# A change to a kernel

A Trainium2 kernel in Tile. Each change is traced through the code before it is run; then its result is given, and at the end why.

## The inputs

From the reference program:

~~~python
kernel_name = 'mk_conv_seq_d2_conv_nhwc64_547b87'
~~~

The reference program's inputs, by name, type and shape:

~~~text
x: float32 [8, 32, 32, 64]
L0_conv_W_curv: float32 [64, 64]
L0_conv_b_curv: float32 [64]
L0_conv_fn_gamma: float32 [64]
L0_conv_fn_beta: float32 [64]
L0_conv_W_det: float32 [64, 64]
L0_conv_b_det: float32 [64]
L0_conv_dw1: float32 [3, 3, 1, 64]
L0_conv_dw2: float32 [3, 3, 1, 64]
L0_conv_bn_gamma: float32 [64]
L0_conv_bn_beta: float32 [64]
L0_conv_W_coeff: float32 [128, 4]
L0_conv_b_coeff: float32 [4]
L0_conv_generators: float32 [4, 64, 64]
L0_conv_W_geo: float32 [384, 64]
L0_conv_b_geo: float32 [64]
L0_conv_W_hol: float32 [3, 64]
L0_conv_b_hol: float32 [64]
L0_conv_W_gate: float32 [64, 64]
L0_conv_b_gate: float32 [64]
L0_conv_layer_scale: float32 [64]
L1_conv_W_curv: float32 [64, 64]
L1_conv_b_curv: float32 [64]
L1_conv_fn_gamma: float32 [64]
L1_conv_fn_beta: float32 [64]
L1_conv_W_det: float32 [64, 64]
L1_conv_b_det: float32 [64]
L1_conv_dw1: float32 [3, 3, 1, 64]
L1_conv_dw2: float32 [3, 3, 1, 64]
L1_conv_bn_gamma: float32 [64]
L1_conv_bn_beta: float32 [64]
L1_conv_W_coeff: float32 [128, 4]
L1_conv_b_coeff: float32 [4]
L1_conv_generators: float32 [4, 64, 64]
L1_conv_W_geo: float32 [384, 64]
L1_conv_b_geo: float32 [64]
L1_conv_W_hol: float32 [3, 64]
L1_conv_b_hol: float32 [64]
L1_conv_W_gate: float32 [64, 64]
L1_conv_b_gate: float32 [64]
L1_conv_layer_scale: float32 [64]
~~~

## The kernel

This version passes the check below. Parts that the changes do not touch are left out, as marked.

~~~python
from contextlib import ExitStack, contextmanager
from itertools import islice
import concourse.bass as bass
import concourse.tile as tile
from concourse import mybir
from concourse._compat import with_exitstack
F32 = mybir.dt.float32
AF = mybir.ActivationFunctionType
ALU = mybir.AluOpType
B, HH, WW, D = 8, 32, 32, 64
S = HH * WW
NB = B // 2
CH = 512
G = 4
SHIFTS = (1, 2, 4)
EPS = 1e-6
P = 128
NW = 341
O1, O2, O3, O4 = 1, 5, 21, 85
VW = NW + 16
MT = ((0, 85), (85, 128), (213, 128))
N_R, N_S, N_F = 85, 149, 213
M_GEO, M_GEOR, M_GN, M_GT, M_END = 6, 12, 15, 19, 23
NRAW = M_END * 64 + 8
B_CURV, B_DET, B_R, B_GATE, B_GEO, B_G, B_END = 0, 1, 2, 5, 6, 10, 14
(V_BCURV, V_GAMMA, V_BETA, V_BDET, V_BR, V_BNG, V_BNB, V_BGEO, V_BHOL, V_BGATE, V_LS, V_WH0) = (
    0, 1, 2, 3, 4, 7, 8, 9, 10, 11, 12, 13)
V_DW1, V_DW2, V_END = 14, 23, 32
C_ID, C_CEN, C_SEL, C_MV, C_MC, C_IDH, C_END = 0, 128, 256, 768, 770, 772, 804
K_MV, K_MC, K_IDH, K_END = 256, 258, 260, 292
SMALL = 8
PAIRS = (3,)
ORDER = """
load:0 words:0 prep:0 stat:0 norm:0 coef:0 geo:0 cv1:0 cv2:0 v0:0 u0:0 u1:0 u2:0 u3:0 tr0:0 v1:0 tr1:0 gram:0 addg:0 fin:0 load:1 stat:1 norm:1 coef:1 geo:1 cv1:1 cv2:1 v0:1 u0:1 u1:1 u2:1 u3:1 tr0:1 v1:1 tr1:1 gram:1 addg:1 fin:1 load:2 stat:2 norm:2 coef:2 geo:2 cv1:2 cv2:2 v0:2 u0:2 u1:2 u2:2 u3:2 tr0:2 v1:2 tr1:2 gram:2 addg:2 fin:2 load:3 stat:3 norm:3 coef:3 geo:3 v0:3 u0:3 u1:3 u2:3 tr0:3 v1:3 tr1:3 gram:3 addg:3 stat:4 norm:4 coef:4 geo:4 cv1:4 cv2:4 u3:3 fin:3 v0:4 u0:4 u1:4 u2:4 u3:4 tr0:4 v1:4 tr1:4 fin:4 stat:5 norm:5 coef:5 geo:5 cv1:5 cv2:5 v0:5 u0:5 u1:5 u2:5 u3:5 tr0:5 v1:5 tr1:5 fin:5 stat:6 norm:6 coef:6 geo:6 cv1:6 cv2:6 v0:6 u0:6 u1:6 u2:6 u3:6 tr0:6 v1:6 tr1:6 fin:6 stat:7 norm:7 coef:7 geo:7 cv1:7 cv2:7 v0:7 u0:7 u1:7 u2:7 u3:7 tr0:7 v1:7 tr1:7 fin:7
"""
class Plan:
    SIGNAL = 0.08
    TABLES = (AF.Tanh, AF.Sqrt)
    class Group:
        pass
    class Engine:
        def __init__(self, plan, name, real):
            self.plan, self.name, self.real = plan, name, real
        def __getattr__(self, op):
            def issue(*args, **kwargs):
                self.plan.add(self.name, op, getattr(self.real, op), args, kwargs)
            return issue
    def __init__(self, tc):
        self.tc = tc
        self.groups = []
        self.open, self.depth = None, 0
        self.access = {}
        self.tags = {}
        self.stage, self.stages = None, {None: []}
    def engine(self, name, real):
        return Plan.Engine(self, name, real)
    def tile(self, pool, shape, tag, name, bufs):
        t = pool.tile(shape, F32, tag=tag, name=name, bufs=bufs)
        self.tags[t.tensor.name] = (tag, bufs)
        return t
    @contextmanager
    def together(self):
        self.depth += 1
        if self.depth == 1:
            self.open = [None]
        yield
        self.depth -= 1
        if self.depth == 0:
            self.open = None
    @staticmethod
    def extent(ap):
# ... lines 72 to 78 left out
        row, col = divmod(ap.offset % dims[0][0], pitch)
        rows = row + 1 + sum(st * (c - 1) // pitch for st, c in dims[1:] if st % pitch == 0)
        span = sum(st * (c - 1) for st, c in dims[1:] if st % pitch)
        if col + span < pitch:
            cols = col + span + 1
        else:
            rows += (col + span) // pitch
            col, cols = 0, pitch
        p = ap.start_partition()
        return ap.tensor.name, p, p + ap.shape[0], row, rows, col, cols, n
    def add(self, engine, op, call, args, kwargs):
        aps = [a for a in list(args) + list(kwargs.values()) if isinstance(a, bass.AP)]
        outs = [args[0]] + [kwargs[k] for k in ("accum_out",) if k in kwargs]
        if self.open is not None and self.open[0] is not None:
            g = self.open[0]
        else:
            g = Plan.Group()
            g.engine, g.calls, g.after, g.order, g.opens, g.users = engine, [], set(), set(), [], []
            g.dma = op == "dma_start"
            g.index = len(self.groups)
            self.groups.append(g)
            self.stages.setdefault(self.stage, []).append(g)
            if self.open is not None:
                self.open[0] = g
        assert g.engine == engine
        g.calls.append((op, call, args, kwargs))
        for a in aps:
            write = any(a is o for o in outs)
            name, *box, _ = self.extent(a)
            seen = self.access.setdefault(name, [])
            if name in self.tags and not seen:
                g.opens.append(name)
            bank = a.space == bass.MemoryType.PSUM
            for i, (h, other, w) in enumerate(seen):
                if h is g:
                    continue
                touch = (write or w) and all(
                    box[d] < other[d + 1] and other[d] < box[d + 1] for d in range(0, 6, 2)
                )
                if touch or (bank and h.engine != engine) or (i == 0 and name in self.tags):
                    (g.order if h.engine == engine and not h.dma and not g.dma else g.after).add(h)
            seen.append((g, box, write))
    def cost(self, g):
        total = transfer = 0.0
        free, begin = {}, -0.03
        for op, _, args, kwargs in g.calls:
            aps = [a for a in list(args) + list(kwargs.values()) if isinstance(a, bass.AP)]
            n = max(self.extent(a)[7] for a in aps)
            if g.dma:
                total += 1.2 if g.engine == "pool" else 0.65
                _, p0, p1, *_, n = self.extent(args[0])
                transfer += (p1 - p0) * n * 4 / (150e3 if "accum_op" in kwargs else 180e3)
            elif g.engine == "pe":
                _, p0, p1, *_, n = self.extent(args[0])
                _, k0, k1, *_ = self.extent(args[1])
                rows = range(k0 // 32, (k1 + 31) // 32) if k1 - k0 <= 64 else range(4)
                cols = range(p0 // 32, (p1 + 31) // 32) if p1 - p0 <= 64 else range(4)
                tiles = [(r, c) for r in rows for c in cols]
                begin = max([begin + 0.055] + [free.get(t, 0.0) for t in tiles])
                k = max(k1 - k0, p1 - p0)
                rate = n / 595 + 0.2 if k <= 32 else n / 620 * (1.12 if k <= 64 or p1 - p0 <= 64 else 1.1) + 0.03
                end = begin + max(rate, 0.12 + (p1 - p0) / 1280)
                free.update((t, end) for t in tiles)
                total = max(total, end)
            elif g.engine == "dve":
                moving = [a for a in aps if self.extent(a)[7] > 1]
                if op == "reciprocal":
                    total += 0.1 + n * 6.5e-3
                elif len(moving) < 3 and all(a.space != bass.MemoryType.PSUM for a in moving):
                    total += 0.14 + n * 0.52e-3
                else:
                    total += 0.14 + n * 1.06e-3
            elif g.engine == "act":
                total += 0.2 + n * 0.833e-3
                g.table = args[2] if op == "activation" and args[2] in self.TABLES else None
            else:
                total += 0.1 + n * (0.5e-3 if op == "memset" else 2.3e-3)
        return total, transfer
    def schedule(self):
        for g in self.groups:
            g.cost, g.transfer = self.cost(g)
            for h in g.after | g.order:
                h.users.append(g)
        sequence = list(self.stages[None])
        left = {stage: iter(groups) for stage, groups in self.stages.items()}
        for word in ORDER.split():
            stage, _, count = word.partition("/")
            sequence += islice(left[stage], int(count) if count else None)
        assert len(sequence) == len(self.groups), "the list leaves something out"
        waiting, free, users, of = {}, {}, {}, {}
        for i, g in enumerate(sequence):
            g.place, g.left = i, len(g.after) + len(g.order)
            for name in g.opens:
                tag, bufs = self.tags[name]
                waiting.setdefault(tag, []).append(name)
                free.setdefault(tag, [0.0] * bufs)
        for name in self.tags:
            users[name] = {id(x[0]) for x in self.access.get(name, ())}
            for i in users[name]:
                of.setdefault(i, []).append(name)
        busy, until = {}, {}
        table = None
        wire = 0.0
        ready = [g for g in self.groups if g.left == 0]
        while ready:
            best = None
            for g in ready:
                t = max([busy.get(g.engine, 0.0)] + [h.end + self.SIGNAL for h in g.after])
                t = max([t] + [h.start if g.engine == "pe" else h.end for h in g.order])
                if best is not None and t > best[0][0]:
                    continue
                need = {}
                for name in g.opens:
                    tag = self.tags[name][0]
                    k = need.get(tag, 0)
                    if waiting[tag][k] != name or k >= len(free[tag]):
                        t = None
                        break
                    t = max(t, free[tag][k])
                    need[tag] = k + 1
                if t is not None and (best is None or (t, g.place) < best[0]):
                    best = ((t, g.place), g)
            assert best is not None, "no buffer comes free"
            (t, _), g = best
            g.start = t
            g.end = t + g.cost
            if g.engine == "act" and not g.dma and g.table not in (None, table):
                table = g.table
                g.end += 1.3
            busy[g.engine] = g.end
            if g.dma:
                wire = max(wire, g.end) + g.transfer
                g.end = wire + 1.9
            elif g.engine == "pe":
                g.end += 0.15
            for name in g.opens:
                tag = self.tags[name][0]
                waiting[tag].pop(0)
                free[tag].pop(0)
            for name in of.get(id(g), ()):
                until[name] = max(until.get(name, 0.0), g.end)
                users[name].discard(id(g))
                if not users[name]:
                    tag = self.tags[name][0]
                    free[tag] = sorted(free[tag] + [until[name] + self.SIGNAL])
            ready.remove(g)
            for u in g.users:
                u.left -= 1
                if u.left == 0:
                    ready.append(u)
        self.span = max(g.end for g in self.groups)
    def issue(self):
        self.schedule()
        for g in sorted(self.groups, key=lambda g: (g.start, g.place)):
            for _, call, args, kwargs in g.calls:
                self.tc.keep_in_program_order(call(*args, **kwargs))
@with_exitstack
def conv_seq_kernel(ctx: ExitStack, tc: tile.TileContext, x, consts, packs, vecs, whols, bcoefs, out):
    nc = tc.nc
    plan = Plan(tc)
# ... lines 239 to 242 left out
    keep = ctx.enter_context(tc.tile_pool(name="keep", bufs=1))
    lay = ctx.enter_context(tc.tile_pool(name="lay", bufs=2))
    work = ctx.enter_context(tc.tile_pool(name="work", bufs=2))
    dram = ctx.enter_context(tc.tile_pool(name="dram", bufs=2, space=bass.MemoryType.DRAM))
    ps = ctx.enter_context(tc.tile_pool(name="ps", bufs=8, space=bass.MemoryType.PSUM))
    counter = [0]
    def name(s):
        counter[0] += 1
        return f"{s}_{counter[0]}"
    def bank(s="ps"):
        return plan.tile(ps, [P, CH], "ps", name(s), 8)
    def small(s):
        return plan.tile(work, [P, CH], "small", name(s), SMALL)
    def wide(s):
        return plan.tile(work, [P, G, CH], "wide", name(s), 4)
    cst = keep.tile([P, K_END], F32, tag="cst", name="cst")
    sp.dma_start(cst[:, 0:256], consts[:, 0:256])
    ident = cst[:, C_ID : C_ID + 128]
    eps_t = keep.tile([P, 1], F32, tag="eps", name="eps_t")
    dve.memset(eps_t, EPS)
    mv = keep.tile([P, 2, 2, 32], F32, tag="mv", name="mv")
    dve.memset(mv, 0.0)
    sel = keep.tile([P, 2, 128], F32, tag="sel", name="sel")
    idh = keep.tile([P, 64], F32, tag="idh", name="idh")
# ... lines 267 to 269 left out
    cen = keep.tile([P, 64], F32, tag="cen", name="cen")
# ... lines 271 to 273 left out
    idq = keep.tile([P, 32], F32, tag="idq", name="idq")
# ... lines 275 to 277 left out
    perm = keep.tile([P, 2, 128], F32, tag="perm", name="perm")
    dve.memset(perm, 0.0)
    turned = ident.rearrange("p (d c b a) -> p a b c d", a=4, b=4, c=4)
# ... lines 281 to 286 left out
    X = keep.tile([P, NB * S], F32, tag="X", name="X")
    XNs = [keep.tile([P, HH + 2, WW + 2], F32, tag=f"XN{i}", name=f"XN{i}") for i in range(3)]
    Y4 = keep.tile([P, 4, 18, WW + 2], F32, tag="Y4", name="Y4")
    pool.memset(Y4, 0.0)
    Y1 = keep.tile([P, HH + 2, WW + 2], F32, tag="Y1", name="Y1")
# ... lines 292 to 296 left out
    def cols(q, c):
        return X[:, q * S + c * CH : q * S + (c + 1) * CH]
    def rows(t, c):
        return t[:, 1 + c * 16 : 17 + c * 16, 1 : WW + 1]
    def img(ap):
        return ap.rearrange("p (r w) -> p r w", w=WW)
    xr = x.rearrange("(h c p n) d -> c p h n d", h=2, c=2 * NB, p=P)
    outr = out.rearrange("(h c p n) d -> c p h (n d)", h=2, c=2 * NB, p=P)
    def load_chunk(q, c):
        xin = plan.tile(work, [P, 4, 2, 64], "small", name("xin"), SMALL)
        for h in range(2):
            (act if h and q == 0 else sp).dma_start(xin[:, :, h, :], xr[2 * q + c, :, h ^ c])
        pt = bank()
        for n in range(4):
            pe.transpose(pt[:, n * 128 : (n + 1) * 128], xin[:, n].rearrange("p h d -> p (h d)"), ident)
        act.copy(cols(q, c).rearrange("p (t n) -> p n t", n=4), pt.rearrange("p (n t) -> p n t", n=4))
    def store_chunk(q, c):
        pt = bank()
        xv = cols(q, c).rearrange("p (t n) -> p n t", n=4)
        for n in range(4):
            pe.transpose(pt[:, n * 128 : (n + 1) * 128], xv[:, n, :], ident)
        yo = plan.tile(work, [P, 2, 256], "small", name("yo"), SMALL)
        act.copy(yo.rearrange("p h (n d) -> p h n d", n=4), pt.rearrange("p (n h d) -> p h n d", n=4, h=2))
        for h in range(2):
            sp.dma_start(outr[2 * q + c][:, h], yo[:, h ^ c])
    class Layer:
        pass
    def letters_of(li):
        L = Layer()
        L.raw = wide(f"raw{li}").rearrange("p g n -> p (g n)")[:, 0:NRAW]
# ... lines 327 to 330 left out
        L.bd = lay.tile([P, B_END, 64], F32, tag="bd", name=f"bd{li}")
# ... lines 332 to 334 left out
        L.gw = lay.tile([P, G, 64], F32, tag="gw", name=f"gw{li}")
        dve.tensor_scalar_mul(L.gw, ga, -0.1)
        return L
    def prepare(L, li):
        side = sp if li else act
        raw, bd, gw = L.raw, L.bd, L.gw
        vec = lay.tile([P, V_END], F32, tag="vec", name=f"vec{li}")
# ... lines 342 to 346 left out
        bco = lay.tile([P, 1], F32, tag="bco", name=f"bco{li}")
# ... lines 348 to 353 left out
        geo = m[:, M_GEO : M_GEO + 6].rearrange("p (s t) d -> p t s d", t=2)
# ... lines 355 to 373 left out
        co = lay.tile([P, 2, 2, 32], F32, tag="co", name=f"co{li}")
# ... lines 375 to 381 left out
        br = lay.tile([P, 3], F32, tag="br", name=f"br{li}")
        tt(br, vec[:, V_BR : V_BR + 3], vec[:, V_BDET : V_BDET + 1].to_broadcast([P, 3]), ALU.add)
        dw2 = lay.tile([P, 9], F32, tag="dw2", name=f"dw2_{li}")
        dve.tensor_scalar_mul(dw2, vec[:, V_DW2 : V_DW2 + 9], vec[:, V_BNG : V_BNG + 1])
        dwx = lay.tile([P, 9], F32, tag="dwx", name=f"dwx{li}")
        for i in range(4):
            act.copy(dwx[i * 32 : i * 32 + 32], dw2[(i ^ 1) * 32 : (i ^ 1) * 32 + 32])
        taps = lay.tile([P, 3, 9, 32], F32, tag="taps", name=f"taps{li}")
        for i, w in enumerate((vec[:, V_DW1 : V_DW1 + 9], dw2, dwx)):
            tt(taps[:, i], w.unsqueeze(2).to_broadcast([P, 9, 32]), idq.unsqueeze(1).to_broadcast([P, 9, 32]), ALU.mult)
        lsh = lay.tile([P, 2], F32, tag="lsh", name=f"lsh{li}")
        dve.tensor_scalar_mul(lsh[:, 0:1], vec[:, V_LS : V_LS + 1], 0.5)
        dve.tensor_scalar_mul(lsh[:, 1:2], vec[:, V_BGATE : V_BGATE + 1], 0.5)
        hbc = lay.tile([P, 1], F32, tag="hbc", name=f"hbc{li}")
        tt(hbc, vec[:, V_BHOL : V_BHOL + 1], vec[:, V_BGEO : V_BGEO + 1], ALU.add)
        tt(hbc, hbc, vec[:, V_WH0 : V_WH0 + 1], ALU.add)
        wh2 = lay.tile([P, 3, 2, 64], F32, tag="wh2", name=f"wh2_{li}")
# ... lines 399 to 402 left out
        L.vec, L.wh, L.bco, L.co, L.hbc, L.br = vec, wh2, bco, co, hbc, br
        L.taps, L.lsh, L.dw2 = taps, lsh, dw2
        return L
    def v1(L, i):
        return L.vec[:, i : i + 1]
    def halves(specs):
        with plan.together():
            for h in range(2):
                for o, wt, mov, flip, start, stop in specs:
                    r = slice(h * 64, (h + 1) * 64)
                    t = (h ^ flip) * 64
                    pe.matmul(o[t : t + 64], wt[r], mov[r], start=start, stop=stop)
    def pairs_of_letters(L):
        gw, bd = L.gw, L.bd
        w2 = plan.tile(lay, [P, 16, 64], "w2", name("w2"), 1)
        for a0 in (0, 2):
            p2 = bank()
            for a in (a0, a0 + 1):
                halves([(p2[:, (a - a0) * 256 : (a - a0 + 1) * 256], bd[:, B_G + a], gw.rearrange("p g d -> p (g d)"),
                         0, True, True)])
            dve.tensor_copy(w2[:, a0 * 4 : a0 * 4 + 8, :].rearrange("p w d -> p (w d)"), p2)
        L.w2 = w2
        L.gram = plan.tile(lay, [P, NW + N_S + N_R], "gram", name("gram"), 1)
        L.parts = {}
    def gram(L, quarter):
        gw, bd, w2 = L.gw, L.bd, L.w2
        W = plan.tile(work, [P, 8, NW], "v", name("W"), 2)
        def js(jh):
            j0 = jh * 32 + quarter * 8
            return slice(j0, j0 + 8)
# ... lines 433 to 470 left out
        L.parts[quarter] = pq = [bank("pq"), bank("pq")]
# ... lines 472 to 482 left out
    def add_gram(L, quarter):
        a = 0
        for pq, m, n, f in zip((0, 1, 1), (P, P, N_R), (NW, N_S, N_R), (0, 0, N_S)):
            to, part = L.gram[0:m, a : a + n], L.parts[quarter][pq][0:m, f : f + n]
            a += n
            if quarter == 0:
                dve.tensor_copy(to, part)
            else:
                dve.tensor_add(to, to, part)
    def traces_of_words(L):
        first, rest, short = L.gram[:, 0:NW], L.gram[:, NW : NW + N_S], L.gram[0:N_R, NW + N_S : NW + N_S + N_R]
        T8 = lay.tile([P, 3, NW], F32, tag="T8", name=name("T8"))
        def turn_short(t, q):
            dve.tensor_copy(t[:, 0:1], q[:, 0:1])
            dve.tensor_scalar_mul(t[:, O1:O2], q[:, O1:O2], -1.0)
            dve.tensor_copy(
                t[:, O2:O3].rearrange("p (a b) -> p a b", a=4), q[:, O2:O3].rearrange("p (b a) -> p a b", a=4)
            )
            dve.tensor_scalar_mul(
                t[:, O3:O4].rearrange("p (a b c) -> p a b c", a=4, b=4),
                q[:, O3:O4].rearrange("p (c b a) -> p a b c", a=4, b=4),
                -1.0,
            )
        turn_short(T8[0:N_R, 0], short)
        turn_short(T8[:, 1], first)
        t1 = T8[:, 1, O4:NW].rearrange("p (a b c d) -> p a b c d", a=4, b=4, c=4)
        qf = first[:, N_F:NW].rearrange("p (d c b a) -> p a b c d", d=2, c=4, b=4)
        qs = first[:, N_S:N_F].rearrange("p (d c b a) -> p a b c d", d=2, c=4, b=4)
        qr = first[:, N_R:N_S].rearrange("p (d c b a) -> p a b c d", d=2, c=4, b=4)
        for a in range(4):
            act.copy(t1[:, a, :, :, 0:2], qf[:, a])
            act.copy(t1[:, a, :, :, 2:4], qs[:, a] if a < 2 else qr[:, a - 2])
        turned = small("turned")
        turn_short(turned[:, 0:N_R], rest)
        tr = turned[:, N_R:N_S].rearrange("p (a b c d) -> p a b c d", a=2, b=4, c=4)
        rr = rest[:, N_R:N_S].rearrange("p (d c b a) -> p a b c d", d=2, c=4, b=4)
        for a in range(2):
            act.copy(tr[:, a], rr[:, a])
        pt = bank()
        with plan.together():
            pe.matmul(pt[:, 0:N_F], perm[:, 0], first[:, 0:N_F], start=True, stop=False)
            pe.matmul(pt[:, 0:N_S], perm[:, 1], turned[:, 0:N_S], start=False, stop=True)
        t2 = T8[:, 2]
        own = t2[:, N_F:NW].rearrange("p (x h d) -> p x h d", h=2, d=2)
        act.copy(t2[:, 0:N_R], pt[:, 0:N_R])
        act.copy(own[:, :, 1], pt[:, N_R:N_S].rearrange("p (x d) -> p x d", d=2))
        act.copy(own[:, :, 0], pt[:, N_S:N_F].rearrange("p (x d) -> p x d", d=2))
        pt = bank()
        pe.transpose(pt[:, 0:128], T8[:, 1, N_F:NW], ident)
        act.copy(t2[:, N_R:N_F], pt[:, 0:128])
        pe.transpose(pt[:, 128:256], t2[:, N_F:NW], ident)
        act.copy(own[:, :, 0], pt[:, 128:256].rearrange("p (x h d) -> p x h d", h=2, d=2)[:, :, 0])
        pt = bank()
        for i in range(2):
            pe.transpose(pt[0:N_R, i * 128 : i * 128 + 128], T8[:, 1 + i, 0:N_R], ident)
        act.copy(T8[0:N_R, 0, N_R:NW], pt[0:N_R, 0:256])
        L.T8 = T8
    class Unit:
        R = None
        @property
        def L(self):
            return Ls[self.n // NB]
    def statistics(U):
        L, q, XN = U.L, U.q, U.XN
        xs = [cols(q, c) for c in range(2)]
        U.xs = [xs[0], exchanged(xs[1], "xf")]
        st = bank("st")
        pc, px = [bank(), bank()], [bank(), bank()]
        halves([(pc[c], L.bd[:, B_CURV], xs[c], c, True, True) for c in range(2)])
        halves([(px[c], cen, xs[c], c, True, True) for c in range(2)])
        U.cv, sqs, t2s = [], [], []
        for c in range(2):
            U.cv.append(small("cv"))
            act.activation(U.cv[c], pc[c], AF.Tanh, bias=v1(L, V_BCURV))
            sqs.append(small("sq"))
            act.activation(sqs[c], px[c], AF.Square)
            act.copy(rows(XN, c), img(px[c]))
            t2s.append(small("t2"))
            act.activation(t2s[c], U.cv[c], AF.Square)
        for j, squares in enumerate((sqs, t2s)):
            with plan.together():
                for c in range(2):
                    for i in range(4):
# ... lines 566 to 569 left out
        U.st = st
    def normalise(U):
        L, XN, st = U.L, U.XN, U.st
        dev = small("dev")
        act.activation(dev[:, 0:256], st[:, 0:256], AF.Sqrt, bias=eps_t)
        rden = plan.tile(work, [P, 128], "rden", name("rden"), 1)
        dve.scalar_tensor_tensor(rden, dev[:, 128:256], 1.0, dev[:, 0:128], ALU.add, ALU.mult)
        dve.reciprocal(rden, rden)
        pr = [bank() for i in range(4)]
        with plan.together():
            for c in range(2):
                for i in range(4):
                    r = slice(32 * i, 32 * i + 32)
                    pe.matmul(pr[i][:, c * 128 : (c + 1) * 128], sel[r, c], rden[r], start=True, stop=True)
        for i in range(4):
            xn = XN[:, 1 : HH + 1].rearrange("p (c i r) w -> p i c r w", c=2, i=4)[:, i, :, :, 1 : WW + 1]
            dve.tensor_mul(xn, xn, pr[i][:, 0:256].rearrange("p (c r w) -> p c r w", c=2, w=WW))
        for c in range(2):
            xn = rows(XN, c)
            act.activation(xn, xn, AF.Identity, bias=v1(L, V_BETA), scale=v1(L, V_GAMMA))
    def coefficients(U, c, f):
        cb = plan.tile(work, [P, G, CH], "cb", name("cb"), 4)
        for h in range(2):
            sp.dma_start(cb[h * 64 : (h + 1) * 64], U.cd[h ^ f, :, c * CH : (c + 1) * CH].partition_broadcast(64))
        return cb
    def coefficients_of(U):
        L, q, XN = U.L, U.q, U.XN
        xn = [rows(XN, c) for c in range(2)]
        pd = [bank(), bank()]
        halves([(pd[c], L.bd[:, B_DET], xn[c], c, True, True) for c in range(2)])
        det, sq = [], []
        for c in range(2):
            det.append(small("det"))
            act.activation(det[c], pd[c], AF.Identity, bias=v1(L, V_BDET))
            sq.append(wide("sq"))
            act.activation(sq[c][:, 3], pd[c], AF.Square, bias=v1(L, V_BDET))
        p8 = bank()
        with plan.together():
            for j, rows8 in enumerate((det, U.cv)):
                for i in range(4):
                    c, t = i // 2, i % 2 * 256
                    pe.matmul(
                        p8[32 * i : 32 * i + 32, 0:256], L.co[:, j, c * (j == 0)], rows8[c][:, t : t + 256], start=(j == 0), stop=(j == 1)
                    )
        c8 = small("c8")
        act.activation(c8[:, 0:256], p8[:, 0:256], AF.Tanh, bias=L.bco)
        cd = plan.tile(dram, [2, G, S + 8], "cd", name("cd"), 4)
        cf = cd.rearrange("h g s -> (h g) s")
        for i in range(4):
            sp.dma_start(cf[:, i * 256 : (i + 1) * 256], c8[32 * i : 32 * i + 8, 0:256])
        sp.dma_start(cf[:, S : S + 8], c8[0:8, 0:8])
        ct = plan.tile(work, [P, 8, 11], "ct", name("ct"), 1)
        sp.dma_start(ct, bass.AP(tensor=cf.tensor, offset=cf.offset, ap=[[8, P], [S + 8, 8], [1, 11]]))
        U.cd = cd
        U.cb = [coefficients(U, 0, 0), coefficients(U, 1, 0)]
        cd8 = plan.tile(work, [P, 11, 8], "cj", name("cj"), 2)
        act.copy(cd8, ct.rearrange("p c j -> p j c"))
        ct = cd8
        u1 = plan.tile(work, [P, 10, 8], "u1", name("u1"), 2)
        dve.tensor_add(u1, ct[:, 0:10], ct[:, 1:11])
        U.ct, U.u1 = ct, u1
        U.sq = sq
    def features(U):
        L, XN, sq = U.L, U.XN, U.sq
        xn = [rows(XN, c) for c in range(2)]
        for i in range(3):
            pr = [bank(), bank()]
            halves([(pr[c], L.bd[:, B_R + i], xn[c], c, True, True) for c in range(2)])
            for c in range(2):
                act.activation(sq[c][:, i], pr[c], AF.Square, bias=L.br[:, i : i + 1])
        pg = [bank(), bank()]
        for i in range(4):
            halves([(pg[c], L.bd[:, B_GEO + i], sq[c][:, i], c, i == 0, i == 3) for c in range(2)])
        U.geo = []
        for c in range(2):
            geo = plan.tile(work, [P, CH], "GEO", name("GEO"), 4)
            act.copy(geo, pg[c])
            U.geo.append(geo)
    def tap(t, i):
        return t[:, i // 3 : i // 3 + HH, i % 3 : i % 3 + WW]
    def inner(t):
        return t[:, 1 : HH + 1, 1 : WW + 1]
    TURN = (0, 2, 1, 3)
    def convolve_on_vector(U):
        act.mul(inner(Y1), tap(U.XN, 0), v1(U.L, V_DW1))
        for i in range(1, 9):
            dve.scalar_tensor_tensor(inner(Y1), tap(U.XN, i), v1(U.L, V_DW1 + i), inner(Y1), ALU.mult, ALU.add)
    def convolve_again_on_vector(U):
        xn = inner(U.XN)
        act.activation(xn, xn, AF.Identity, bias=v1(U.L, V_BNB), scale=-1.0)
        for i in range(9):
            dve.scalar_tensor_tensor(xn, tap(Y1, i), U.L.dw2[:, i : i + 1], xn, ALU.mult, ALU.add)
    def shifted(i, k):
        return 16 * k + i // 3, 16 * k + i // 3 + 16, i % 3, i % 3 + WW
    def convolve_once(U):
        if U.n in PAIRS:
            return
        if U.n - 1 not in PAIRS:
            convolve_on_vector(U)
            return
        pair = (units[U.n - 1], U)
        py = [bank("py") for k in range(4)]
        for part in range(3):
            with plan.together():
                for i in range(3 * part, 3 * part + 3):
                    for r in range(4):
                        p = slice(32 * r, 32 * r + 32)
                        for k in range(4):
                            o = (r + TURN[k]) % 4 * 32
                            y0, y1, x0, x1 = shifted(i, k % 2)
                            V = pair[k // 2]
                            pe.matmul(
                                py[k][o : o + 32], V.L.taps[p, 0, i], V.XN[p, y0:y1, x0:x1],
                                start=(i == 0), stop=(i == 8),
                            )
        for k in range(4):
            act.copy(Y4[:, k, 1:17, 1 : WW + 1], img(py[k]))
            row, of = (17, slice(0, WW)) if k % 2 == 0 else (0, slice(CH - WW, CH))
            for h in range(2):
                act.copy(Y4[h * 64 : (h + 1) * 64, k, row, 1 : WW + 1], py[k ^ 1][(1 - h) * 64 : (2 - h) * 64, of])
    def convolve_again(U):
        if U.n in PAIRS:
            return
        if U.n - 1 not in PAIRS:
            convolve_again_on_vector(U)
            return
        pair = (units[U.n - 1], U)
        py = [bank("py") for k in range(4)]
        for part in range(3):
            with plan.together():
                for i in range(3 * part, 3 * part + 3):
                    for r in range(4):
# ... lines 702 to 706 left out
                                py[k][o : o + 32], pair[k // 2].L.taps[p, 1 + TURN[k] % 2, i], Y4[p, k, y0:y1, x0:x1],
                                start=(i == 0), stop=(i == 8),
                            )
        for k in range(4):
            V = pair[k // 2]
            xn = rows(V.XN, k % 2)
            dve.scalar_tensor_tensor(xn, img(py[k]), v1(V.L, V_BNB), xn, ALU.add, ALU.subtract)
    def exchanged(src, s):
        t = small(s)
        d = t if len(src.shape) == 2 else img(t)
        for h in range(2):
            act.copy(d[h * 64 : (h + 1) * 64], src[(1 - h) * 64 : (2 - h) * 64])
        return t
    def spread(cb, xk):
        u = wide("u")
        if len(xk.shape) == 2:
            dve.tensor_mul(u, cb, xk.unsqueeze(1).to_broadcast([P, G, CH]))
        else:
            dve.tensor_mul(
                u.rearrange("p g (r w) -> p g r w", w=WW),
                cb.rearrange("p g (r w) -> p g r w", w=WW),
                xk.unsqueeze(1).to_broadcast([P, G, CH // WW, WW]),
            )
        return u
    def apply(L, us, more=()):
        pa = [bank(), bank()]
        with plan.together():
            for g in range(G):
                halves([(pa[c], L.bd[:, B_G + g], us[c][:, g], c, g == 0, g == G - 1 and not more) for c in range(2)])
            for i, pair in enumerate(more):
                halves([(pa[c], idh, pair[c], c, False, i == len(more) - 1) for c in range(2)])
        return pa
    def word_coefficients(U, b):
        ct, u1 = U.ct, U.u1
        bs = slice(4 * b, 4 * b + 4)
        tt = dve.tensor_tensor
        u2 = plan.tile(work, [P, 10, 4, 4], "u2", name("u2"), 2)
        tt(
            u2,
            ct[:, 0:10, bs].unsqueeze(3).to_broadcast([P, 10, 4, 4]),
            ct[:, 1:11, bs].unsqueeze(2).to_broadcast([P, 10, 4, 4]),
            ALU.mult,
        )
        u2f = u2.rearrange("p j a b -> p j (a b)")
        v = plan.tile(work, [P, 8, NW], "v", name("v"), 2)
        pool.memset(v[:, 0:8, 0:1], 1.0)
        a1, b1 = u1[:, 0:8, bs], u1[:, 2:10, bs]
        a2, b2 = u2f[:, 0:8], u2f[:, 2:10]
        tt(v[:, 0:8, O1:O2], a1, b1, ALU.add)
        t2 = small("t2v")[:, 0:128].rearrange("p (j a b) -> p j a b", j=8, a=4)
        tt(
            t2,
            a1.unsqueeze(3).to_broadcast([P, 8, 4, 4]),
# ... lines 760 to 771 left out
        )
        t3 = small("t3v")
        tt(
            t3.rearrange("p (j a b) -> p j a b", j=8, b=4),
# ... lines 776 to 786 left out
        pv = plan.tile(work, [P, 4, VW], "pv", name("pv"), 2)
# ... lines 788 to 792 left out
    def correlate(U, v, pv, mi):
        m0, mn = MT[mi]
        n = VW if mi == 0 else NW
        pc = bank("pc")
        with plan.together():
          for j in range(4):
            pe.matmul(pc[0:mn, 0:n], v[:, 4 + j, m0 : m0 + mn], pv[:, j, 0:n], start=(j == 0), stop=(j == 3))
        return pc
    def contract(U, b, mi, pc):
        mn = MT[mi][1]
        if U.R is None:
            U.R = plan.tile(work, [P, 3, 2, 2], "R", name("R"), 2)
            U.R2 = plan.tile(work, [1, 2], "R2", name("R2"), 2)
        T8, R, R2 = U.L.T8, U.R, U.R2
        dump = small("dump")
        dve.scalar_tensor_tensor(
            dump[0:mn, 0:NW], pc[0:mn, 0:NW], 1.0, T8[0:mn, mi], ALU.mult, ALU.mult,
# ... lines 810 to 817 left out
    def hol_bias(U):
        L, R, R2 = U.L, U.R, U.R2
        dve.tensor_add(R[:, 1], R[:, 1], R[:, 2])
        dve.tensor_add(R[0:N_R, 1], R[0:N_R, 1], R[0:N_R, 0])
        dve.tensor_add(R[0:1, 1, 1], R[0:1, 1, 1], R[0:1, 0, 0])
        ph = bank()
        o = ph[:, 0:2]
        with plan.together():
            pe.matmul(o, L.wh[:, 2], R[:, 1, 0], start=True, stop=False)
            pe.matmul(o, L.wh[:, 1], R[:, 1, 1], start=False, stop=False)
            pe.matmul(o, L.wh[0:1, 0], R2[0:1], start=False, stop=True)
        hb = plan.tile(work, [P, 2], "hb", name("hb"), 2)
        act.activation(hb[0:64], ph[0:64, 0:2], AF.Identity, bias=L.hbc[0:64])
        for i in range(2):
            act.activation(hb[64:128, i : i + 1], ph[64:128, 1 - i : 2 - i], AF.Identity, bias=L.hbc[64:128])
        return hb
    def start_skip(U):
        U.pa = apply(U.L, [spread(U.cb[c], U.xs[c]) for c in range(2)])
    def second_skip(U):
        turned = plan.tile(work, [P, G, CH], "cb", name("cb"), 4)
        for h in range(2):
            act.copy(turned[h * 64 : (h + 1) * 64], U.cb[1][(1 - h) * 64 : (2 - h) * 64])
        cbs = [U.cb[0], turned]
        us = []
        for c in range(2):
            us.append(spread(cbs[c], U.pa[c]))
            y1 = small("y1")
            act.mul(y1, U.pa[c], -0.3)
            pool.dma_start(cols(U.q, c), y1, accum_op=ALU.add)
        U.pa = apply(U.L, us)
    def third_skip(U):
        us = []
        for c in range(2):
            u = wide("u")
            dve.scalar_tensor_tensor(
                u, U.pa[c].unsqueeze(1).to_broadcast([P, G, CH]), -0.001, U.cb[c], ALU.mult, ALU.mult
            )
            us.append(u)
            y2 = small("y2")
            act.mul(y2, U.pa[c], 0.03)
            x = cols(U.q, c)
            if c == 0:
                pool.dma_start(x, y2, accum_op=ALU.add)
            else:
                for h in range(2):
                    pool.dma_start(x[h * 64 : (h + 1) * 64], y2[(1 - h) * 64 : (2 - h) * 64], accum_op=ALU.add)
        pa = apply(U.L, us)
        for c in range(2):
            x = cols(U.q, c)
            dve.tensor_add(x, x, pa[c])
    def traces(U, b, vp):
        pcs = [correlate(U, *vp, mi) for mi in range(3)]
        for mi in range(3):
            contract(U, b, mi, pcs[mi])
    def stream(U):
        cx = [rows(U.XN, c) for c in range(2)]
        us = [spread(U.cb[c], cx[c]) for c in range(2)]
        for c in range(2):
            dve.tensor_add(img(U.geo[c]), img(U.geo[c]), cx[c])
        pa = apply(U.L, us, more=(U.geo,))
        U.stream = [small("stream"), small("stream")]
        for c in range(2):
            act.copy(U.stream[c], pa[c])
    def finish(U):
        L = U.L
        hb = hol_bias(U)
        for c in range(2):
            act.activation(U.stream[c], U.stream[c], AF.Identity, bias=hb[:, c : c + 1])
        pg = [bank(), bank()]
        end = U.n == 2 * NB - 1
        halves([(pg[c], L.bd[:, B_GATE], U.stream[c], 0 if end else c, True, True) for c in range(2)])
        for c in range(2):
            gate = small("gate")
            act.activation(gate, pg[c], AF.Tanh, bias=L.lsh[:, 1:2], scale=0.5)
            if c and not end:
                gate = exchanged(gate, "gx")
            dve.scalar_tensor_tensor(gate, gate, 1.0, U.stream[c], ALU.add, ALU.mult)
            x = cols(U.q, c)
            dve.scalar_tensor_tensor(x, gate, L.lsh[:, 0:1], x, ALU.mult, ALU.add)
        if U.last:
            for c in range(2):
                store_chunk(U.q, c)
    units = []
    for n in range(2 * NB):
        U = Unit()
        U.n, U.q, U.last, U.XN = n, n % NB, n >= NB, XNs[n % 3]
        units.append(U)
    Ls = [None, None]
    def load(U):
        if not U.last:
            if U.n == 0:
                Ls[0] = letters_of(0)
# ... lines 910 to 918 left out
    def prepare_next(U):
        if U.n == 0:
            Ls[1] = letters_of(1)
            prepare(Ls[1], 1)
    def gram_of_next(U):
        if U.n < 4:
            if U.n == 0:
                pairs_of_letters(Ls[1])
            gram(Ls[1], U.n)
    def add_gram_of_next(U):
        if U.n < 4:
            add_gram(Ls[1], U.n)
        if U.n == 3:
            traces_of_words(Ls[1])
    def first_words(U):
        if U.n == 0:
            pairs_of_letters(Ls[0])
            for quarter in range(4):
                gram(Ls[0], quarter)
                add_gram(Ls[0], quarter)
            traces_of_words(Ls[0])
    def first_v(U):
        U.v0 = word_coefficients(U, 0)
    def second_v(U):
        U.v1 = word_coefficients(U, 1)
    def first_traces(U):
        traces(U, 0, U.v0)
    def second_traces(U):
        traces(U, 1, U.v1)
    stages = dict(
        load=load,
        words=first_words,
        prep=prepare_next,
        stat=statistics,
        norm=normalise,
        coef=coefficients_of,
        geo=features,
        cv1=convolve_once,
        cv2=convolve_again,
        v0=first_v,
        u0=start_skip,
        u1=second_skip,
        u2=third_skip,
        u3=stream,
        tr0=first_traces,
        v1=second_v,
        tr1=second_traces,
        gram=gram_of_next,
        addg=add_gram_of_next,
        fin=finish,
    )
    late = ("u3", "fin")
    def record(U, names):
        for stage in names:
            plan.stage = f"{stage}:{U.n}"
            stages[stage](U)
    for U in units:
        for stage in stages:
            if U.n not in PAIRS or stage not in late:
                record(U, [stage])
            if stage == "cv2" and U.n - 1 in PAIRS:
                record(units[U.n - 1], late)
    plan.issue()
# ... lines 982 to 996 left out
def _layer(np, inputs, li):
    w = {k[len(f"L{li}_conv_") :]: np.asarray(v) for k, v in inputs.items() if k.startswith(f"L{li}_conv_")}
    geo = w["W_geo"].reshape(6, 64, 64)
    mats = [w["W_curv"], w["W_det"]] + [np.roll(w["W_det"], s, axis=1) for s in SHIFTS] + [w["W_gate"]]
    mats += list(geo) + [np.roll(geo[2 * i + 1], s, axis=0) for i, s in enumerate(SHIFTS)]
    mats += list(w["generators"]) + [g.T for g in w["generators"]]
    mats += [w["W_coeff"][:64], w["W_coeff"][64:]]
# ... lines 1004 to 1014 left out
def kernel(**inputs):
# ... lines 1016 to 1019 left out
    from concourse.bass_utils import run_bass_kernel_spmd as _run
    nc = _bacc.Bacc("TRN2", target_bir_lowering=False, num_devices=1)
    arrays = {}
    def given(name, a):
        a = _np.ascontiguousarray(a)
        arrays[name] = a
        return nc.dram_tensor(name, a.shape, _mybir.dt.from_np(a.dtype), kind="ExternalInput").ap()
# ... lines 1027 to 1030 left out
    out = nc.dram_tensor("out_0", (B * S, D), _mybir.dt.float32, kind="ExternalOutput").ap()
    with _tile.TileContext(nc) as tc:
        conv_seq_kernel(tc, x, consts, *args, out)
    r = _run(nc, [arrays], core_ids=[0])
    return _np.asarray(r.results[0]["out_0"]).reshape(B, HH, WW, D)
~~~

## The check

Each version is built for the chip and then run in the instruction-level simulator with its race detector on. The run must end, and the outputs must be finite and agree with the reference within bounds. A version can fail by a data race, a semaphore race, a deadlock, NaN or inf, wrong values, a read of memory that it has not written, or a refusal by the build. The simulator fills memory that was never written with NaN and refuses most reads of bytes that still belong to an earlier tile. Tile gives a tile its slot at its first write; tiles of one tag take their slots in the order in which the code first writes them, while other ready work may be reordered; a deadlock over slots is found when the kernel is built.

## Change 1, to the kernel above

~~~diff
--- before.py
+++ after.py
@@ -29,9 +29,10 @@
 C_ID, C_CEN, C_SEL, C_MV, C_MC, C_IDH, C_END = 0, 128, 256, 768, 770, 772, 804
 K_MV, K_MC, K_IDH, K_END = 256, 258, 260, 292
 SMALL = 8
+COPIED = (3,)
 PAIRS = (3,)
 ORDER = """
-load:0 words:0 prep:0 stat:0 norm:0 coef:0 geo:0 cv1:0 cv2:0 v0:0 u0:0 u1:0 u2:0 u3:0 tr0:0 v1:0 tr1:0 gram:0 addg:0 fin:0 load:1 stat:1 norm:1 coef:1 geo:1 cv1:1 cv2:1 v0:1 u0:1 u1:1 u2:1 u3:1 tr0:1 v1:1 tr1:1 gram:1 addg:1 fin:1 load:2 stat:2 norm:2 coef:2 geo:2 cv1:2 cv2:2 v0:2 u0:2 u1:2 u2:2 u3:2 tr0:2 v1:2 tr1:2 gram:2 addg:2 fin:2 load:3 stat:3 norm:3 coef:3 geo:3 v0:3 u0:3 u1:3 u2:3 tr0:3 v1:3 tr1:3 gram:3 addg:3 stat:4 norm:4 coef:4 geo:4 cv1:4 cv2:4 u3:3 fin:3 v0:4 u0:4 u1:4 u2:4 u3:4 tr0:4 v1:4 tr1:4 fin:4 stat:5 norm:5 coef:5 geo:5 cv1:5 cv2:5 v0:5 u0:5 u1:5 u2:5 u3:5 tr0:5 v1:5 tr1:5 fin:5 stat:6 norm:6 coef:6 geo:6 cv1:6 cv2:6 v0:6 u0:6 u1:6 u2:6 u3:6 tr0:6 v1:6 tr1:6 fin:6 stat:7 norm:7 coef:7 geo:7 cv1:7 cv2:7 v0:7 u0:7 u1:7 u2:7 u3:7 tr0:7 v1:7 tr1:7 fin:7
+load:0 words:0 prep:0 stat:0 norm:0 coef:0 geo:0 cv1:0 cv2:0 v0:0 u0:0 u1:0 u2:0 gp:0 u3:0 tr0:0 v1:0 tr1:0 gram:0 addg:0 fin:0 load:1 stat:1 norm:1 coef:1 geo:1 cv1:1 cv2:1 v0:1 u0:1 u1:1 u2:1 gp:1 u3:1 tr0:1 v1:1 tr1:1 gram:1 addg:1 fin:1 load:2 stat:2 norm:2 coef:2 geo:2 cv1:2 cv2:2 v0:2 u0:2 u1:2 u2:2 gp:2 u3:2 tr0:2 v1:2 tr1:2 gram:2 addg:2 fin:2 load:3 stat:3 norm:3 coef:3 geo:3 v0:3 u0:3 u1:3 u2:3 tr0:3 v1:3 tr1:3 gram:3 addg:3 stat:4 norm:4 coef:4 geo:4 cv1:4 cv2:4 u3:3 fin:3 v0:4 u0:4 u1:4 u2:4 gp:4 u3:4 tr0:4 v1:4 tr1:4 fin:4 stat:5 norm:5 coef:5 geo:5 cv1:5 cv2:5 v0:5 u0:5 u1:5 u2:5 gp:5 u3:5 tr0:5 v1:5 tr1:5 fin:5 stat:6 norm:6 coef:6 geo:6 cv1:6 cv2:6 v0:6 u0:6 u1:6 u2:6 gp:6 u3:6 tr0:6 v1:6 tr1:6 fin:6 stat:7 norm:7 coef:7 geo:7 cv1:7 cv2:7 v0:7 u0:7 u1:7 u2:7 gp:7 u3:7 tr0:7 v1:7 tr1:7 fin:7
 """
 class Plan:
     SIGNAL = 0.08
@@ -134,10 +135,10 @@
                 rows = range(k0 // 32, (k1 + 31) // 32) if k1 - k0 <= 64 else range(4)
                 cols = range(p0 // 32, (p1 + 31) // 32) if p1 - p0 <= 64 else range(4)
                 tiles = [(r, c) for r in rows for c in cols]
-                begin = max([begin + 0.055] + [free.get(t, 0.0) for t in tiles])
+                begin = max([begin + (0.055 if k1 - k0 <= 32 else 0.03)] + [free.get(t, 0.0) for t in tiles])
                 k = max(k1 - k0, p1 - p0)
-                rate = n / 595 + 0.2 if k <= 32 else n / 620 * (1.12 if k <= 64 or p1 - p0 <= 64 else 1.1) + 0.03
-                end = begin + max(rate, 0.12 + (p1 - p0) / 1280)
+                rate = n / 595 + 0.2 if k <= 32 else n / 620 * 1.08
+                end = begin + max(rate, 0.1 + (p1 - p0) / 1280)
                 free.update((t, end) for t in tiles)
                 total = max(total, end)
             elif g.engine == "dve":
@@ -147,7 +148,7 @@
                 elif len(moving) < 3 and all(a.space != bass.MemoryType.PSUM for a in moving):
                     total += 0.14 + n * 0.52e-3
                 else:
-                    total += 0.14 + n * 1.06e-3
+                    total += 0.1 + n * 1.055e-3
             elif g.engine == "act":
                 total += 0.2 + n * 0.833e-3
                 g.table = args[2] if op == "activation" and args[2] in self.TABLES else None
@@ -634,17 +635,29 @@
         xn = [rows(XN, c) for c in range(2)]
         for i in range(3):
             pr = [bank(), bank()]
-            halves([(pr[c], L.bd[:, B_R + i], xn[c], c, True, True) for c in range(2)])
+            halves([(pr[c], L.bd[:, B_R + i], xn[c], c ^ (i < 2 and U.n not in COPIED), True, True) for c in range(2)])
             for c in range(2):
                 act.activation(sq[c][:, i], pr[c], AF.Square, bias=L.br[:, i : i + 1])
-        pg = [bank(), bank()]
-        for i in range(4):
-            halves([(pg[c], L.bd[:, B_GEO + i], sq[c][:, i], c, i == 0, i == 3) for c in range(2)])
-        U.geo = []
-        for c in range(2):
-            geo = plan.tile(work, [P, CH], "GEO", name("GEO"), 4)
-            act.copy(geo, pg[c])
-            U.geo.append(geo)
+        if U.n in COPIED:
+            pg = [bank(), bank()]
+            for i in range(4):
+                halves([(pg[c], L.bd[:, B_GEO + i], sq[c][:, i], c, i == 0, i == 3) for c in range(2)])
+            U.geo = []
+            for c in range(2):
+                geo = plan.tile(work, [P, CH], "GEO", name("GEO"), 2)
+                act.copy(geo, pg[c])
+                U.geo.append(geo)
+    def feature_sums(U):
+        if U.n in COPIED:
+            return
+        U.sums = [bank(), bank()]
+        w = U.L.bd[:, B_GEO : B_GEO + 4]
+        with plan.together():
+            for i in range(2):
+                for k in (i, i + 2):
+                    j = 2 * i + 2 - k
+                    halves([(U.sums[0], w[:, k], U.sq[0][:, k], int(k < 2), i == 0 and k == i, False),
+                            (U.sums[1], w[:, j], U.sq[1][:, j], int(j < 2), i == 0 and k == i, False)])
     def tap(t, i):
         return t[:, i // 3 : i // 3 + HH, i % 3 : i % 3 + WW]
     def inner(t):
@@ -728,11 +741,12 @@
                 xk.unsqueeze(1).to_broadcast([P, G, CH // WW, WW]),
             )
         return u
-    def apply(L, us, more=()):
-        pa = [bank(), bank()]
+    def apply(L, us, more=(), pa=None):
+        first = pa is None
+        pa = pa or [bank(), bank()]
         with plan.together():
             for g in range(G):
-                halves([(pa[c], L.bd[:, B_G + g], us[c][:, g], c, g == 0, g == G - 1 and not more) for c in range(2)])
+                halves([(pa[c], L.bd[:, B_G + g], us[c][:, g], c, first and g == 0, g == G - 1 and not more) for c in range(2)])
             for i, pair in enumerate(more):
                 halves([(pa[c], idh, pair[c], c, False, i == len(more) - 1) for c in range(2)])
         return pa
@@ -872,12 +886,19 @@
     def stream(U):
         cx = [rows(U.XN, c) for c in range(2)]
         us = [spread(U.cb[c], cx[c]) for c in range(2)]
-        for c in range(2):
-            dve.tensor_add(img(U.geo[c]), img(U.geo[c]), cx[c])
-        pa = apply(U.L, us, more=(U.geo,))
+        if U.n in COPIED:
+            for c in range(2):
+                dve.tensor_add(img(U.geo[c]), img(U.geo[c]), cx[c])
+            pa = apply(U.L, us, more=(U.geo,))
+            U.stream = [small("stream"), small("stream")]
+            for c in range(2):
+                act.copy(U.stream[c], pa[c])
+            return
+        turned = exchanged(cx[1], "cx")
+        apply(U.L, us, pa=U.sums)
         U.stream = [small("stream"), small("stream")]
-        for c in range(2):
-            act.copy(U.stream[c], pa[c])
+        dve.tensor_add(img(U.stream[0]), img(U.sums[0]), cx[0])
+        dve.tensor_add(U.stream[1], U.sums[1], turned)
     def finish(U):
         L = U.L
         hb = hol_bias(U)
@@ -953,6 +974,7 @@
         norm=normalise,
         coef=coefficients_of,
         geo=features,
+        gp=feature_sums,
         cv1=convolve_once,
         cv2=convolve_again,
         v0=first_v,
~~~

### Trace

1. The diff, hunk by hunk.
- Constants: adds `COPIED = (3,)`; `ORDER` gains `gp:n` between `u2:n` and `u3:n` for every unit but 3.
- `cost`, PE and DVE branches: new time constants; they move `g.start`, so the issue order.
- `features`: `pr[c]` flip becomes `c ^ (i < 2 and U.n not in COPIED)`; the `pg`/`GEO` path stays for unit 3 only, `GEO` bufs 4 to 2; new `feature_sums` opens two `ps` banks `U.sums` and reads `U.sq` (tag `wide`, 4 slots).
- `apply`: may take `pa`, then no `start`.
- `stream`: other units use `exchanged(cx[1], "cx")` (tag `small`), accumulate into `U.sums`, add on DVE.
- `stages`: `gp` recorded between `geo` and `cv1`.

2. `ORDER` count. `feature_sums` returns at once for unit 3, so no stage `gp:3` is created and none is listed. The other seven are listed once each, and `assert len(sequence) == len(self.groups)` holds.

3. Flips. `halves` writes `o[t : t + 64]` with `t = (h ^ flip) * 64`, reading `mov[r]` at half h. Before: `sq[c]` had flip c, `pg[c]` flip c again, so `geo` lay in the XN layout; the `idh` matmul with flip c moved it to layout c. Now, for i = 0, 1: `sq[c][:, i]` has layout c^1; i = 2 keeps c; `sq[c][:, 3]` comes from `pd[c]` with flip c. `feature_sums` flips by `int(k < 2)`: k = 0, 1 give c^1^1 = c, k = 2, 3 give c^0 = c. `apply` writes `pa[c]` with flip c. All terms land in layout c. The bias `L.br[:, i]` and weights `wt[r]` must be alike in both halves; the passing code already applies them to layouts 0 and 1, for c = 0 and 1, so both layouts are served. `bd` and `vec` are filled in lines left out.

4. The loop of `feature_sums`. i = 0, k = 0: j = 2, start True. i = 0, k = 2: j = 0. i = 1, k = 1: j = 3. i = 1, k = 3: j = 1. Each bank gets terms 0 to 3 once. In the first call `sums[0]` is written at partitions 64:128 (h = 0), then 0:64 (h = 1), both with start; `sums[1]` at 0:64, then 64:128. The Trainium skill, PSUM — Partial Sum Buffer, states that a starting matmul clears the bits only on the quadrants it writes, so the second half leaves the first intact. The later `apply` has `first` False and adds onto set bits; nothing else starts in those banks while the tiles live.

5. Row tiles on one bank. The same page warns that writes from different row tiles into one bank and quadrant collide. Call k = 0 ends with rows 64:128 writing `sums[0][0:64]` and `sums[1][64:128]`; call k = 2 begins with rows 0:64 writing `sums[0][0:64]` (flip 0), then `sums[1][64:128]` (flip 1). Two row tiles thus reach one bank and quadrant with one matmul between, which itself occupies rows 64:128. A collision here is possible, not shown certain; it stays as a second suspicion.

6. `stream` operands. `dve.tensor_add(img(U.stream[0]), img(U.sums[0]), cx[0])` and `dve.tensor_add(U.stream[1], U.sums[1], turned)` each take one PSUM input, all starting at partition 0. `turned` is written on both halves by `act.copy` and has layout 1, matching `sums[1]`. These are legal and fully written.

7. The `wide` tag: 4 slots. `schedule` builds `waiting[tag]` in `ORDER` sequence and a tile opens only when `waiting[tag][k] == name` and a slot is free. Unit 0 opens: `raw0`, `raw1` (readers in `letters_of`, `prepare`, partly left out), `sq[0]`, `sq[1]` at `coef`, then two `u` each at `u0`, `u1`, `u2`, `u3`. Before, `sq` was freed at `geo`. Now `sq` is held until `gp`. With `sq` holding 2 slots, `u0` takes the other 2; they come free after `apply`; `u1` and `u2` reuse them in turn. `L.raw` is kept for `prepare`, which is listed ahead of `stat:0` and needs nothing of unit 0 in the printed lines. Two slots suffice for units 0 to 2.

8. The `ps` tag: 8 banks, opened in sequence. `U.sums` opens after the banks of `u2`, though recorded earlier. At `u1`: `pa` of `u0` (2) plus new 2; at `u2` the same; `gp` 2 more, held to the adds of `u3`. `u3` opens no bank. `tr0` opens three `pc`: 2 + 3 fits, and each is freed by `contract`. `cv1`, `cv2` open none outside the pair. No shortage for the ordinary units.

9. Is `wide` enough around the pair? Sequence: `coef:4` opens `sq[0]`, `sq[1]` of unit 4; `u3:3` opens two `u`; total 4. `u3:3` needs `cv2:4`, whose four `py` banks come in sequence before those of `u3:3`; `cv1:4` needs 4 banks, freed by the `Y4` copies. The `u` of `u3:3` come free after `apply`, whose banks precede `u0:4`. Then `u0:4`, `u1:4`, `u2:4` cycle through 2 slots and `gp:4` frees `sq`. Unit 3's `sq` is freed at `geo:3`. `GEO` with 2 slots holds unit 3's two tiles only. No cycle forms.

10. The next unit against the held `sq`. `coef:n+1` opens its `sq` after `u3:n` in sequence. `u3:n` opens `u[0]`, `u[1]` while `sq` of unit n may still hold 2; `gp:n` needs only banks and `sq`. The slots of `u2:n` are freed by its `apply`, whose banks precede `gp:n`. At worst `u0:n+1` waits on `u3:n`'s `apply`, which needs `U.sums`, already open. This drains.

11. Recording order against dependence. `add` draws edges in recording order: `geo`, `gp`, ..., `u3`. `gp` reads `sq` after the activations that write it; `apply` follows `gp` on `U.sums` through `i == 0 and name in self.tags` and the overlap test. The DVE adds follow both PE groups through `bank and h.engine != engine`. `cx` is read after `cv2` and before the next writer of that XN, unit n+3, as recorded. Tile adds its own waits on the issued order, and first writes follow the `waiting` order that the plan has simulated.

12. The `small` tag: 8 slots. `stream` opens `turned` plus two `stream`, held to `fin`; `turned` is freed by the second add. Between `u3` and `fin` come `dump`, `t2v`, `t3v`, all short-lived in the printed lines; `gram` is left out. At `u3:3`, unit 3 takes the old path. SBUF shrinks by two `GEO` slots of 2 KiB, and no tag grows.

13. Time constants. They alter only the order among groups not tied by `after`, `order` and slot rules, so values do not depend on them.

14. Weighing. Layouts, start flags, slots and banks close. The riskiest new access is the change of row tile onto `U.sums[0][0:64]` in step 5. What stands between the two writes is the spec order in `halves`, `for o, wt, mov, flip, start, stop in specs`, which places the `sums[1]` matmul between them; the Trainium skill, TensorE: Matmul & The Clock Gate, states that matmuls start and end in program order, which narrows but does not wholly remove the overlap. The `j = 2 * i + 2 - k` pairing keeps concurrent row tiles of one call on different quadrants of each bank. A data race on that bank is the only fault left standing, and it is possible rather than certain. The forecast leans to a pass.

Verdict before the run: it passes the check (chance of passing: 62 in 100).

### Result

The version failed with a data race.

~~~text
PsumBankConflict: PSUM bank conflict (core 0): PE WRITE(ps_112_218) and the earlier PE WRITE(ps_112_218) both use PSUM bank 7, partitions 0-31, and nothing orders them: the earlier instruction is PE instruction #429 and engine PE is only synchronized with PE instructions through #410. PSUM collision: two Tensor Engine matmuls from different row tiles (stationary operands at SBUF partitions 64 and 0, tiling mode 64x64) write the same PSUM bank quadrant (partitions 0-63 and 0-63) without ordering. The PE array runs different row tiles of one tiling mode concurrently; on trn2 this is NRT error 1004 (PSUM_COLLISION) at 4 or more fp32 columns per matmul and silently wrong sums at 1-2 columns.
Prior Instruction I-1790 :  PE Matmult out=[dt.float32@ps_112_218_set:[[512, 64], [1, 512]]] in=[dt.float32@sq_95_201_set+131072:[[2048, 64], [1, 512]], dt.float32@bd0_84_set+57728:[[896, 64], [1, 64]]] start_tensor_calc=True stop_tensor_calc=False tile_size=(64, 64) tile_position=(64, 0) 
Current Instruction I-1792 :  PE Matmult out=[dt.float32@ps_112_218_set:[[512, 64], [1, 512]]] in=[dt.float32@sq_95_201_set+1024:[[2048, 64], [1, 512]], dt.float32@bd0_84_set+512:[[896, 64], [1, 64]]] start_tensor_calc=False stop_tensor_calc=False tile_size=(64, 64) tile_position=(0, 0) 
~~~

## Trying a fix

Step 5 found it: `ps_112_218` is `U.sums[0]`, bank 7. I-1790 (k = 0, rows 64) and I-1792 (k = 2, rows 0) both write partitions 0-63 unordered. A repair must feed each bank quadrant from one row tile, including the terms of `apply`.

~~~diff
--- before.py
+++ after.py
@@ -598,5 +598,5 @@
         xn = [rows(XN, c) for c in range(2)]
         pd = [bank(), bank()]
-        halves([(pd[c], L.bd[:, B_DET], xn[c], c, True, True) for c in range(2)])
+        halves([(pd[c], L.bd[:, B_DET], xn[c], c * (U.n in COPIED), True, True) for c in range(2)])
         det, sq = [], []
         for c in range(2):
@@ -611,5 +611,5 @@
                     c, t = i // 2, i % 2 * 256
                     pe.matmul(
-                        p8[32 * i : 32 * i + 32, 0:256], L.co[:, j, c * (j == 0)], rows8[c][:, t : t + 256], start=(j == 0), stop=(j == 1)
+                        p8[32 * i : 32 * i + 32, 0:256], L.co[:, j, c * (j == 0 and U.n in COPIED)], rows8[c][:, t : t + 256], start=(j == 0), stop=(j == 1)
                     )
         c8 = small("c8")
@@ -636,5 +636,5 @@
         for i in range(3):
             pr = [bank(), bank()]
-            halves([(pr[c], L.bd[:, B_R + i], xn[c], c ^ (i < 2 and U.n not in COPIED), True, True) for c in range(2)])
+            halves([(pr[c], L.bd[:, B_R + i], xn[c], c * (U.n in COPIED), True, True) for c in range(2)])
             for c in range(2):
                 act.activation(sq[c][:, i], pr[c], AF.Square, bias=L.br[:, i : i + 1])
@@ -654,9 +654,6 @@
         w = U.L.bd[:, B_GEO : B_GEO + 4]
         with plan.together():
-            for i in range(2):
-                for k in (i, i + 2):
-                    j = 2 * i + 2 - k
-                    halves([(U.sums[0], w[:, k], U.sq[0][:, k], int(k < 2), i == 0 and k == i, False),
-                            (U.sums[1], w[:, j], U.sq[1][:, j], int(j < 2), i == 0 and k == i, False)])
+            for i in range(4):
+                halves([(U.sums[c], w[:, i], U.sq[c][:, i], c, i == 0, False) for c in range(2)])
     def tap(t, i):
         return t[:, i // 3 : i // 3 + HH, i % 3 : i % 3 + WW]
~~~

Outside unit 3 all four squares now keep the layout of `XN`, and both `feature_sums` and `apply` use flip c, so each half of a bank has one row tile and every term lands in layout c. The new risk is `L.co`: its filling is left out, and variant 0 must suit `det` in layout 0 for c = 1, as it does for c = 0. Slot and bank counts do not change. A hidden second fault weighs more than this. Chance of passing: 85 in 100.

The patched version passed the check.

The pass bears out that one row tile per bank half removes the conflict, and it supports the `L.co` choice, whose filling is left out. The patched version was not run on a chip. The patch cures the fault. It gives up the opposite flips of `pd` and `pr` between chunks 0 and 1 outside unit 3. "must feed each bank quadrant from one row tile" is too strict: a wait for completion of the earlier matmul at each change of row tile also serves.

## Why change 1 failed

The message and the Trainium skill, PSUM — Partial Sum Buffer, agree on the rule: different row tiles writing one bank and quadrant can collide unless software synchronizes them. In-order queueing on TensorE is not that synchronization. With 512 columns a chip would likely return error 1004 (not run). The earlier kernel kept flip `c` fixed per bank in `pg` and `apply`, so each quadrant had one row tile.

The trace in hindsight. Step 5 found the pair, with correct partitions, but rated it "possible, not shown certain". Step 14 then relied on spec order and on program order, which "narrows but does not wholly remove the overlap", and forecast a pass with the suspicion still open.

Step 14 took queue order plus one matmul in between as near separation, and neither step looked for a wait. The matmul page cited in step 14 also states that matmuls in distinct row groups run concurrently, starting about 4 ns apart. In-order start and end therefore do not exclude overlap.

The printed code showed all 16 matmuls in one `plan.together()`. Their `sq` inputs come from `coef` and `geo`, so no operand depends on an earlier matmul of the group. No schedule supplies the missing order. The flips of `U.sums[0]` run 1, 0, 1, 0, so each of its halves changes row tile three times, not just at the pair of step 5. Those of `U.sums[1]` run 0, 1, 0, 1.

Step 14 also credits the `j = 2 * i + 2 - k` pairing with keeping the row tiles of one call on different quadrants of each bank. That credit is false: each bank has one flip per call, so its two halves are apart whatever `j` is, and the pairing only gives the two banks opposite flips.

To carry over. When matmuls that write one PSUM bank, accumulating or not, come from different row tiles, list the row tile that writes each quadrant in issue order. At every change of row tile within a quadrant between matmuls of one tiling mode, require a wait for completion of the earlier matmul or an explicit drain, since queue order on TensorE does not give one.
